# A change to a kernel

A Trainium2 kernel in raw Bass for eight cores. Each change is traced through the code before it is run; then its result is given, and at the end why.

## The inputs

From the reference program:

~~~python
kernel_name = 'mk_perceiver_d2_seqx_r4_91d9c7'
~~~

The reference program's inputs, by name, type and shape, before any split over the cores:

~~~text
x: float32 [4, 64, 1024]
ctx_4096: float32 [4, 1024, 1024]
L0_xattn_x1_scale: float32 [1]
L0_xattn_x1_zp: float32 [1]
L0_xattn_x2_scale: float32 [1]
L0_xattn_x2_zp: float32 [1]
L0_attn_w_qkv: float32 [1536, 1024]
L0_attn_w_o: float32 [1024, 1024]
L0_ffn_weight: float32 [1024, 1024]
L0_ffn_bias: float32 [1024]
L0_ffn_gate_w: float32 [8, 1024]
L0_ffn_in_channel_scale: float32 [8, 1024]
L0_ffn_out_channel_scale: float32 [8, 1024]
L1_xattn_Wq: float32 [1024, 4096]
L1_xattn_Wk: float32 [1024, 512]
L1_xattn_Wv: float32 [1024, 512]
L1_xattn_Wo: float32 [4096, 1024]
L1_attn_w_qkv: float32 [6144, 1024]
L1_attn_w_dense: float32 [1024, 4096]
L1_ffn_gate_qweight: int32 [128, 2752]
L1_ffn_gate_scales: float32 [8, 2752]
L1_ffn_gate_qzeros: int32 [8, 344]
L1_ffn_gate_g_idx: int32 [1024]
L1_ffn_up_qweight: int32 [128, 2752]
L1_ffn_up_scales: float32 [8, 2752]
L1_ffn_up_qzeros: int32 [8, 344]
L1_ffn_up_g_idx: int32 [1024]
L1_ffn_down_qweight: int32 [344, 1024]
L1_ffn_down_scales: float32 [21, 1024]
L1_ffn_down_qzeros: int32 [21, 128]
L1_ffn_down_g_idx: int32 [2752]
~~~

## The kernel

This version passes the check below. Parts that the changes do not touch are left out, as marked.

~~~python
from contextlib import ExitStack
import numpy as np
import concourse.bass as bass
from concourse import mybir
F32 = mybir.dt.float32
BF16 = mybir.dt.bfloat16
I32 = mybir.dt.int32
U8 = mybir.dt.uint8
ALU = mybir.AluOpType
ACT = mybir.ActivationFunctionType
AX = mybir.AxisListType.X
CORES = 8
P = 128
B, S, D = 4, 64, 1024
HALF = D // 2
KT = D // P
# ... lines 17 to 24 left out
KTX = NKX // P + 1
UNITS = HX // 2
SCX = float(HDX) ** -0.5
H1, KV1, HD1 = 32, 8, 128
INTER, PACK = 2752, 8
RI = INTER // PACK
RB = [(0, 128), (128, 128), (256, RI - 256)]
IQ = INTER // 4
PIECES = [(0, 512), (512, IQ - 512)]
S3W = IQ + PIECES[1][1]
GROUPS = 8, INTER // 128
ND = 24
NS = 288
SOWN = S // 2
# ... lines 39 to 41 left out
FIRST, USE_NO, SPLIT_CHUNKS = {}, {}, []
# ... lines 43 to 68 left out
def build(nc, a, y_d):
    with ExitStack() as ctx:
# ... lines 71 to 74 left out
        V, A, M, G = nc.vector, nc.scalar, nc.tensor, nc.gpsimd
        x = sb("x", [P, HALF], F32)
        ln = sb("ln", [P, HALF], F32)
        xT = sb("xT", [P, KT, S], F32)
        xTh = sb("xT_hi", [P, KT, S], BF16)
        xTl = sb("xT_lo", [P, KT, S], BF16)
        ident = sb("ident", [P, P], F32)
        identh = sb("ident_bf16", [P, P], BF16)
        swap = sb("swap", [P, P], F32)
        own = sb("own", [P, S], F32)
# ... lines 85 to 107 left out
        def bank(i, n=1):
            return ps[:, i:i + n, :].rearrange("p b c -> p (b c)")
        def half(h):
            return slice(64 * h, 64 * h + 64)
        w_in = sems(" ".join(f"w_in{i}" for i in range(NF)))
        w_first = sems("w_first0 w_first1")
        split_hi_done, split_lo_done, w_used = sems("split_hi_done split_lo_done w_used")
# ... lines 115 to 121 left out
        def natural_chunk(name, c, kts, lhs, out, first, last):
# ... lines 123 to 128 left out
            ins.then_inc(w_used, 1)
# ... lines 130 to 140 left out
        def ln_swap(k):
            M.wait_ge(ln_stat, k + 1)
            M.matmul(bank(SWAP_BANK[k])[:, 0:6], swap[:], stats[:, 0:6], start=True, stop=True,
                     skip_group_check=True).then_inc(ln_swapped, 1)
# ... lines 145 to 148 left out
        def ln_root(k):
            A.wait_ge(ln_var, k + 1)
            A.activation(std, mean_var[:, 1:2], ACT.Sqrt, bias=epsc).then_inc(ln_std, 1)
        def ln_finish(k):
            V.wait_ge(ln_std, k + 1)
            dchain(V.reciprocal(rstd, std))
            V.tensor_scalar(ln[:], x[:], mean_var[:, 0:1], rstd, ALU.subtract, ALU.mult).then_inc(ln_rows, 1)
# ... lines 156 to 165 left out
        def turn_scalar(n):
            A.wait_ge(tr_done, 2 * n + 1)
            A.copy(blocks_of(xT[:], 0, 2), turned(bank(TURN_BANKS[n][0]), 2)).then_inc(tr_act, 1)
        def turn_vector(n):
            V.wait_ge(tr_done, 2 * n + 2)
            V.tensor_copy(blocks_of(xT[:], 2, 2), turned(bank(TURN_BANKS[n][1]), 2)).then_inc(tr_dve, 1)
# ... lines 172 to 195 left out
        def split_hi(name, i, halves=(0, 1)):
# ... lines 197 to 199 left out
            for h in halves:
# ... lines 201 to 205 left out
                A.copy(split_target(name, i)[0][:, c], slot(g)[:, c]).then_inc(split_hi_done, 1)
# ... lines 207 to 240 left out
        def kv_scalar(n):
            A.wait_ge(kv_done, n + 1)
            A.copy(*kv_target(n, 0)).then_inc(kv_hi, 1)
        def kv_vector(n):
            V.wait_ge(kv_hi, n + 1)
            dst, src = kv_target(n, 1)
            V.tensor_tensor(dst, src, kv_target(n, 0)[0], ALU.subtract).then_inc(kv_lo, 1)
# ... lines 248 to 277 left out
        qx = [c3(HX * S).rearrange("p (h t) -> p h t", h=HX) for _ in range(2)]
        qrow3 = [c3(HALF, F32) for _ in range(2)]
# ... lines 280 to 282 left out
        qw = ca5(2 * INTER, I32).rearrange("p (m n) -> p m n", m=2)
        hot = ca5(2 * PACK * P)
        assert ca5.at <= 2 * KT * D
        ca3 = Carve(region_a, ca5.at * 2)
        probx = [ca3(NKX, F32) for _ in range(2)]
        at_hot3 = ca3.at
        pTx = [ca3(KTX * P).rearrange("p (t c) -> p t c", t=KTX) for _ in range(2)]
        orow = [ca3(P, F32) for _ in range(2)]
# ... lines 291 to 293 left out
        mx, nmax, den, rden = (column(2) for _ in range(4))
        esum = column(4).rearrange("p (u c) -> p u c", u=2)
        mx_lat = column(UNITS)
# ... lines 297 to 306 left out
        qrow1 = [c4(HALF, F32) for _ in range(2)]
        krow1 = c4(HALF, F32)
        qT1 = [c4(8 * S, F32).rearrange("p (h t) -> p h t", h=8) for _ in range(2)]
# ... lines 310 to 312 left out
        prob1 = [c4(4 * S, F32).rearrange("p (i c) -> p i c", i=4) for _ in range(2)]
        pT1 = [c4(2 * P, F32).rearrange("p (i c) -> p i c", i=2) for _ in range(2)]
# ... lines 315 to 319 left out
        WD_BANK = 4
# ... lines 321 to 327 left out
        codes = [ca6(INTER, I32) for _ in range(2)]
        sz = cc6(INTER, F32)
        hotT = cc6((2 * PACK + ND) * 32, F32).rearrange("p (c g) -> p c g", g=32)
        szd = cc6(D, F32)
        szd3 = szd.rearrange("p (c j) -> p c j", j=PACK)
        zd = cc6(D // PACK, I32)
        assert cc6.at * 2 <= FFN_C
        cb6 = Carve(region_b)
        qd = cb6(3 * D, I32).rearrange("p (r n) -> p r n", r=3)
        assert cb6.at * 2 <= AT_V1
        hrow, sil = cb6(IQ, F32), cb6(IQ, F32)
        hT = cb6(6 * P, F32).rearrange("p (n c) -> p n c", c=P)
        xs_sb, hs_sb = cb6(SOWN, F32), cb6(SOWN, F32)
        codes_d = [cb6(D, I32) for _ in range(2)]
# ... lines 342 to 344 left out
        n_tables = 2 * PACK + ND
        hot3 = Carve(region_a, at_hot3 * 2)(n_tables * P)
        gT, iota = sb("gT", [P, n_tables], I32), sb("iota", [P, 32], F32)
        spread_of, level = sb("spread_of", [P, 96], F32), column(4)
        gTf, gTn = column(n_tables), column(n_tables)
        qw_in, qd_in, part_in_a, part_in_b, part_step, ffn_in = sems("qw_in qd_in part_in_a part_in_b part_step ffn_in")
        identh_set, hot3_set, hot_done, hot_act, s3_set, zeros_set, rows_set = sems(
            "identh_set hot3_set hot_done hot_act s3_set zeros_set rows_set")
        xj_done, xj_act, xj_dve, xs_done, xs_ready, scale_spread, code_kept, scale_kept, weight_vec, weight_pool, unpacked, gu_used = sems(
            "xj_done xj_act xj_dve xs_done xs_ready scale_spread code_kept scale_kept weight_vec weight_pool unpacked gu_used")
        sil_done, h_done, ht_done, ht_act, ht_dve, hs_done, hs_ready, y_done, y_ready, out_done = sems(
            "sil_done h_done ht_done ht_act ht_dve hs_done hs_ready y_done y_ready out_done")
        UNIT_ITEMS = [(e + 2 * b, m, q) for m in range(2) for e in range(2) for b in range(4) for q in range(3)]
# ... lines 358 to 366 stand in the diff
            return ring[:, g, o:o + 1024]
        def w_pair(i):
            return w_slot(i).rearrange("p (h n) -> p h n", h=2)
# ... lines 370 to 382 stand in the diff
        def vecs_below(i):
            return i - pools_below(i)
        def made(eng, i):
            if i in POOL_NO:
                eng.wait_ge(weight_pool, POOL_NO[i] + 1)
# ... lines 388 to 400 stand in the diff
            j, rb = DOWN_ITEMS[i - NP]
            code = codes_d[(i - NP) // 4 % 2][0:RB[rb][1]].bitcast(U8)
            return w_pair(i)[0:RB[rb][1]], code.rearrange("p (h n e) -> p h n e", h=2, e=4)[:, :, :, j // 2]
        def scale_of(i):
            pair = ps[:, expand_bank(i):expand_bank(i) + 2, :]
            if i < NP and i % 3 == 2:
                return pair[:, :, 0:2 * PIECES[1][1]].rearrange("p b (i n) -> p b i n", i=2)
            return pair if i < NP else pair[0:RB[DOWN_ITEMS[i - NP][1]][1]]
        def pool_rows(i):
            return P if i < NP else RB[DOWN_ITEMS[i - NP][1]][1]
# ... lines 411 to 417 stand in the diff
            j, rb = DOWN_ITEMS[u]
            return 3 * j + rb, RB[rb][1], j % 2 * 3 + rb, j // 2
        HOT_TURNS = n_tables // 4
        HOT_BANK = 4
        def first_table(i):
            return 4 * i
        def tables_after(c):
            return [c - 4] if 4 <= c < 4 + HOT_TURNS else []
        def hot_target(i):
            t = first_table(i)
            return (hot, hotd)[t >= 2 * PACK][:, (t - 2 * PACK if t >= 2 * PACK else t) * P:][:, 0:512]
        block = ctx.enter_context(nc.Block())
        @block.sync
        def _(sp):
            def load(g):
                if g >= NF:
# ... lines 434 to 436 left out
                    else:
                        sp.wait_ge(w_used, USE_NO[before])
                sp.dma_start(slot(g), a["stream"][g]).then_inc(w_in[g % NF], 16)
            for g, h in FIRST_HALVES:
                c = slice(h * CH // 2, (h + 1) * CH // 2)
                sp.dma_start(slot(g)[:, c], a["stream"][g][:, c]).then_inc(w_in[g] if h else w_first[g], 16)
            sp.dma_start(x[:], a["x"]).then_inc(x_in, 16)
            for dst, src in ((ident[:], "ident"), (swap[:], "swap"), (par, "small")):
                sp.dma_start(dst, a[src]).then_inc(const_in, 16)
            for g in range(2, FIRST["q0"]):
                load(g)
            for dst, src in ((mask[:], "mask"), (rope.rearrange("p a c -> p (a c)"), "rope"), (blockmask, "blockmask"),
                             (bias, "bias"), (scales0[0:8], "scales0"), (gate0.rearrange("p k e -> p (k e)"), "gate0"),
                             (own[:], "own"), (iota[:], "iota"), (gT[:], "g_rows"), (spread_of[:], "spread_of"),
                             (level, "level")):
                sp.dma_start(dst, a[src]).then_inc(small_in, 16)
            for g in range(FIRST["q0"], FIRST["k1"] + NF):
                load(g)
            sp.wait_ge(x_new, 4)
            for m in range(2):
                sp.dma_start(sz[group_rows(m)], a["s_gu"][m]).then_inc(ffn_in, 16)
                sp.dma_start(zc[group_rows(m)], a["z_gu"][m]).then_inc(ffn_in, 16)
            for dst, src in ((szd[0:32], a["s_d"]), (zd[0:32], a["z_d"])):
                sp.dma_start(dst, src).then_inc(ffn_in, 16)
# ... lines 461 to 463 left out
            for dst, src in ((qd[:, 0:2], a["qd"][0:256].rearrange("(r p) n -> p r n", p=P)),
                             (qd[0:RI - 256, 2], a["qd"][256:RI])):
                sp.dma_start(dst, src).then_inc(qd_in, 16)
# ... lines 467 to 470 left out
        def _(_g):
            G.memset(epsc, EPS).then_inc(pads_set, 1)
            G.memset(vblk.rearrange("p j c -> p (j c)"), 0.0).then_inc(pads_set, 1)
            G.wait_ge(const_in, 48)
            G.tensor_copy(identh[:], ident[:]).then_inc(identh_set, 1)
            s3_all = s3.rearrange("p m n -> p (m n)")
            parts = [(src, c, min(NS, width - c)) for src, width in (("s3_gu", 2 * S3W), ("s3_d", HALF))
                     for c in range(0, width, NS)]
            def fetch(i):
                src, c, n = parts[i]
                G.dma_start(s_in_f[i % 2][:, 0:n], a[src][:, c:c + n]).then_inc((part_in_a, part_in_b)[i % 2], 16)
            step = Chain(G, part_step)
            G.wait_ge(small_in, SMALL)
            G.wait_ge(x_new, 3)
            fetch(0)
            for i, (src, c, n) in enumerate(parts):
                if i + 1 < len(parts):
                    fetch(i + 1)
                if i == 2:
                    G.wait_ge(kv_done, 16)
                    G.dma_start(qw, a["qw"]).then_inc(qw_in, 16)
                G.wait_ge((part_in_a, part_in_b)[i % 2], 16 * (i // 2 + 1))
                f, rest = s_in_f[i % 2][:, 0:n], s_rest[:, 0:n]
                dst = (s3_all if src == "s3_gu" else s3d)[:, c:c + n]
                d = int(src == "s3_d")
                second, third = level[:, d:d + 1], level[:, 2 + d:3 + d]
                step(G.tensor_scalar(dst, f, second, None, ALU.mult))
                step(G.tensor_tensor(rest, f, dst, ALU.subtract))
                step(G.tensor_scalar(dst, rest, third, None, ALU.mult))
                step(G.tensor_tensor(rest, rest, dst, ALU.subtract))
# ... lines 501 to 507 stand in the diff
                rows = pool_rows(i)
                G.tensor_tensor(w_slot(i)[0:rows], code_sb[n % 2][0:rows], scale_sb[n % 2][0:rows], ALU.mult
                                ).then_inc(weight_pool, 1)
        @block.tensor
        def _(_m):
            for k in range(KT):
                M.wait_ge(split_lo_done, SPLIT_AT[FIRST["kvx"] + k // 2, k % 2])
                for n in range(4):
                    ins = kv_steps(n, (k,))
                    if k == KT - 1:
# ... lines 518 to 534 left out
            weights("q0", bank(2), xT_of)
# ... lines 536 to 538 left out
            for b in range(4):
                ins = M.transpose(bank(0)[:, b * P:(b + 1) * P], qrow0[:, b * P:(b + 1) * P], ident[:])
            ins.then_inc(qk_turned, 1)
            M.wait_ge(rot_done, 2)
            for j in range(KV0):
                ins = M.transpose(bank(1 if j < 4 else 4)[:, j % 4 * S:(j % 4 + 1) * S], krow0[0:S, j * P:(j + 1) * P],
                                  ident[0:S, 0:S])
# ... lines 546 to 551 left out
            for b in range(4):
                for h in range(2):
                    ins = M.matmul(bank(2, 2)[half(h), b * 256:(b + 1) * 256], qT0[:, b * P + h * S:b * P + (h + 1) * S],
                                   kblk[:, 4 * h + b].rearrange("p h c -> p (h c)"), start=True, stop=True,
                                   skip_group_check=True)
# ... lines 557 to 560 left out
            for i in range(8):
                ins = M.transpose(bank(i // 4)[:, i % 4 * P:(i % 4 + 1) * P],
                                  prob0[:, 2 * i:2 * i + 2, :].rearrange("p h c -> p (h c)"), ident[:])
# ... lines 564 to 568 left out
            for h in range(2):
                for i in range(8):
                    j, o = 4 * h + i // 2, i % 2
                    ins = M.matmul(bank(2 + h)[half(o), j % 4 * S:(j % 4 + 1) * S], vblk[:, j, :], pT0[:, i, h * S:(h + 1) * S],
                                   start=True, stop=True, skip_group_check=True)
# ... lines 574 to 586 left out
            for k in range(KT):
                for h in range(2):
                    ins = M.matmul(bank(1)[half(h), 0:8], xT_of(k), gate0[:, k, :], start=(k == 0), stop=(k == KT - 1),
                                   skip_group_check=True)
# ... lines 591 to 593 left out
            M.transpose(bank(0)[0:8, 0:P], route, ident[:]).then_inc(routeT_done, 1)
# ... lines 595 to 631 left out
            def scores(n):
                for q in range(2):
                    for pi, (a_, w) in enumerate(PAIRS):
                        ins = M.matmul(bank(2 * (n % 2) + q), qx[a_][:, 2 * n:2 * n + 2, :].rearrange("p h t -> p (h t)"),
                                       kx[w][:, n // 4, q * 512:(q + 1) * 512], start=(pi == 0), stop=(pi == 2),
                                       skip_group_check=True)
# ... lines 638 to 675 left out
            def turn_out(n):
# ... lines 677 to 679 left out
                M.transpose(out_block, orow[n % 2], ident[:]).then_inc(ot_done, 1)
# ... lines 681 to 686 left out
            for n in range(UNITS):
# ... lines 688 to 701 left out
                for kt in range(KTX):
                    rows = 64 if kt == KTX - 1 else P
                    for pi, (a_, w) in enumerate(PAIRS):
                        ins = M.matmul(pv_block, pTx[a_][0:rows, kt, :], vx[w][0:rows, kt, (n // 4) * P:(n // 4 + 1) * P],
                                       start=(kt == 0 and pi == 0), stop=(kt == KTX - 1 and pi == 2),
                                       skip_group_check=True)
# ... lines 708 to 718 left out
            for i in range(4):
                ins = M.transpose(bank(5)[:, i * P:(i + 1) * P], krow1[:, i * P:(i + 1) * P], ident[:])
            ins.then_inc(trk1_done, 1)
            def turn_tables(i):
# ... lines 723 to 725 left out
                for t in range(4):
                    table = first_table(i) + t
                    ins = M.matmul(bank(HOT_BANK)[:, t * P:(t + 1) * P], hot3[:, table * P:(table + 1) * P],
                                   identh[:], start=True, stop=True, skip_group_check=True)
# ... lines 730 to 736 left out
            def turn_queries1(b):
# ... lines 738 to 741 left out
                for i in range(4):
                    ins = M.transpose(bank(5)[:, i * P:(i + 1) * P], qrow1[b % 2][:, i * P:(i + 1) * P], ident[:])
                ins.then_inc(trq1_done, 1)
            def scores1(b):
                M.wait_ge(qT1_ready, b + 1)
                for i in range(4):
                    ins = M.matmul(bank(6 + b % 2)[:, i * S:(i + 1) * S],
                                   qT1[b % 2][:, 2 * i:2 * i + 2, :].rearrange("p h t -> p (h t)"),
                                   kT1[:, 2 * b + i // 2, :], start=True, stop=True, skip_group_check=True)
                ins.then_inc(sc_done1, 1)
            def turn_probs1(b):
                M.wait_ge(probs1, b + 1)
                for i in range(2):
                    ins = M.transpose(bank(6 + b % 2)[:, 256 + i * P:256 + (i + 1) * P],
                                      prob1[b % 2][:, 2 * i:2 * i + 2, :].rearrange("p h c -> p (h c)"), ident[:])
                ins.then_inc(pt_done1, 1)
            def values1(b):
# ... lines 759 to 762 left out
                for i in range(4):
                    o = i % 2
                    ins = M.matmul(bank(o)[:, i // 2 * P:(i // 2 + 1) * P], v1[half(o), 2 * b + i // 2, :],
                                   pT1[b % 2][half(o), i // 2, :], start=True, stop=True, skip_group_check=True)
                ins.then_inc(av_done1, 1)
            def dense(c0, n):
                for c in range(c0, c0 + n):
# ... lines 770 to 772 left out
                    natural_chunk("wd1", c, 2, lambda k: att1[:, k, :], bank(WD_BANK), c == 0, c == 15)
# ... lines 774 to 780 left out
                scores1(b)
                if b < 3:
                    queries1(b + 1, 2, 2)
                else:
                    dense(2, 5)
                turn_probs1(b)
                if b < 3:
                    turn_queries1(b + 1)
                values1(b)
            def expand(i):
# ... lines 791 to 798 stand in the diff
                    M.wait_ge(weight_vec, VEC_NO[i] - 1)
                b = expand_bank(i)
                if i < NP:
                    j, m, q = UNIT_ITEMS[i]
                    table = slice((m * PACK + j) * P, (m * PACK + j + 1) * P)
                    for part in range(2 if q == 2 else 1):
                        w = PIECES[q // 2][1]
                        c0 = (PIECES[1][0] if q == 2 else 0) + part * w
                        for h in range(2):
                            r = slice(64 * (q % 2) + 32 * h, 64 * (q % 2) + 32 * h + 3 * GROUPS[0])
                            ins = M.matmul(bank(b + h)[:, part * w:(part + 1) * w], hot[r, table], s3[r, m, c0:c0 + w],
                                           start=True, stop=True, skip_group_check=True)
                else:
                    t, rows, _, _ = down_tile(i - NP)
                    for h in range(2):
                        r = slice(64 * h, 64 * h + 3 * GROUPS[1])
# ... lines 815 to 820 stand in the diff
            M.wait_ge(att1_ready, 8)
            for c in range(8, 16):
# ... lines 823 to 833 stand in the diff
                    ins.then_inc(xj_done, 1)
            for i in range(NW - 2, NW):
                expand(i)
            M.wait_ge(xj_act, 1)
            M.wait_ge(xj_dve, 1)
# ... lines 839 to 845 stand in the diff
            def zero_products(m, q):
                q0, w = PIECES[q]
                M.wait_ge(xs_ready, 2)
                M.wait_ge(zeros_set, 3)
                for c in range(4):
                    M.matmul(gu_bank(m, q)[tile(c), 0:w], xs_sb[group_rows(m), :],
# ... lines 852 to 858 stand in the diff
                if q == 0:
                    continue
# ... lines 861 to 866 stand in the diff
                    zero_products(m, q - 1)
                for c in range(4):
                    w = w_four(t)[:, c % 2, c // 2] if q == 2 else w_pair(t - 1 + c // 2)[:, c % 2]
                    ins = M.matmul(gu_bank(m, q - 1)[tile(c), 0:w.shape[1]], xT[:, j, 0:SOWN], w, start=(j == 0),
                                   stop=(j == PACK - 1), skip_group_check=True)
                ins.then_inc(gu_used, 3 - q)
            for i in range(expanded, NP + EARLY):
                expand(i)
            for n in range(6):
# ... lines 876 to 893 stand in the diff
                               start=(u == 0), stop=(u == ND - 1), skip_group_check=True)
# ... lines 895 to 901 stand in the diff
                for d in range(4):
                    M.matmul(down_block[tile(d)], hT[0:rows, n, tile(c)],
                             w_slot(NP + u)[0:rows, d * 256:(d + 1) * 256], start=False, stop=False, skip_group_check=True)
            M.wait_ge(hs_ready, 1)
            for d in range(4):
                ins = M.matmul(down_block[tile(d)], hs_sb[0:32, :], szd[0:32, d * 256:(d + 1) * 256],
                               start=False, stop=True, skip_group_check=True)
            ins.then_inc(y_done, 1)
        @block.scalar
        def _(_a):
# ... lines 912 to 922 left out
            ln_root(0)
# ... lines 924 to 931 left out
            ln_root(1)
# ... lines 933 to 935 left out
            A.wait_ge(w_used, used("kv0", 2))
            for h in range(2):
                A.copy(vblk[half(h), :, h * HD0:(h + 1) * HD0],
# ... lines 939 to 941 left out
            A.copy(qT0, bank(0)).then_inc(q_act, 1)
# ... lines 943 to 954 left out
            A.copy(pT0[:, 0:4, :], bank(0).rearrange("p (i c) -> p i c", i=4)).then_inc(pt_act0, 1)
            A.wait_ge(av_done0, 1)
            A.copy(xT[:, 0:4, :], bank(2)[:, 0:256].rearrange("p (j c) -> p j c", j=4)).then_inc(av_act0, 1)
            kv_scalar(10)
            ln_root(2)
# ... lines 960 to 965 left out
            A.copy(oscale, bank(2)).then_inc(oscale_kept, 1)
            turn_scalar(3)
            kv_scalar(13)
            ln_root(3)
# ... lines 970 to 973 left out
            A.copy(xTh[:], xT[:]).then_inc(xh_done, 1)
            def query_rows(b):
                A.wait_ge(w_used, used("wq", 4 * b + 4))
                if b >= 2:
                    A.wait_ge(trq_done, b - 1)
                A.copy(qrow3[b % 2], bank(2 + b % 2)).then_inc(qrow_done, 1)
            def queries_hi(b):
                A.wait_ge(trq_done, b + 1)
                A.copy(blocks_of(qx[0][:, 8 * b:8 * b + 8, :], 0, 4), turned(bank(TURN_QX[b]), 4)).then_inc(qx_hi, 1)
            def latents_kept(h):
                A.wait_ge(lat_done, h + 1)
                A.copy(lat[:, 8 * h:8 * h + 8, :], bank(4).rearrange("p (n c) -> p n c", c=S)).then_inc(lat_kept, 1)
            query_rows(0)
            A.wait_ge(latkv_done, 1)
            A.copy(vx[0][0:S, KTX - 1, :], bank(4)[0:S]).then_inc(latv_hi, 1)
            A.copy(krow3[64:128], bank(4)[64:128]).then_inc(krow_ready, 1)
# ... lines 990 to 993 left out
            A.copy(kx[0][:, :, C:NKX], bank(5)[:, 0:KVX * S].rearrange("p (h c) -> p h c", h=KVX)).then_inc(latk_hi, 1)
# ... lines 995 to 1001 left out
            def out_columns(n):
                A.wait_ge(ot_done, n + 1)
                A.copy(ox[:, 2 * n:2 * n + 2, :], out_block.rearrange("p (h t) -> p h t", h=2)).then_inc(ox_done, 1)
# ... lines 1005 to 1014 left out
            for n in range(UNITS):
                for q in range(3):
                    A.wait_ge(px_done, 3 * n + q + 1)
                    k = 1 if q == 2 else 4
                    rows = 64 if q == 2 else P
                    if q == 2 and n >= 1:
                        out_columns(n - 1)
                    A.copy(pTx[0][0:rows, 4 * q:4 * q + k, :], key_block(q).rearrange("p (k c) -> p k c", k=k)
# ... lines 1023 to 1026 left out
            ln_root(4)
            turn_scalar(5)
            A.wait_ge(w_used, used("k1", 4))
            A.copy(krow1, bank(0)).then_inc(krow1_ready, 1)
            A.wait_ge(w_used, used("v1", 4))
            for o in range(2):
                A.copy(v1[half(o), 0:4, :], bank(1)[half(0)].rearrange("p (i c) -> p i c", i=4)).then_inc(v1_ready, 1)
            A.wait_ge(trk1_done, 1)
            A.copy(blocks_of(kT1, 0, 4), turned(bank(5), 4)).then_inc(kT1_ready, 1)
            def query_rows1(b):
                A.wait_ge(w_used, used("q1", 4 * b + 4))
                A.copy(qrow1[b % 2], bank(2 + b % 2)).then_inc(qrow1_ready, 1)
            def tables_kept(c):
                for i in tables_after(c):
                    A.wait_ge(hot_done, i + 1)
                    A.copy(hot_target(i), bank(HOT_BANK)).then_inc(hot_act, 1)
            def query_columns1(b):
                A.wait_ge(trq1_done, b + 1)
                A.copy(blocks_of(qT1[b % 2], 0, 4), turned(bank(5), 4)).then_inc(qT1_ready, 1)
            query_rows1(0)
            query_columns1(0)
            for b in range(4):
                tables_kept(4 * b + 4)
                tables_kept(4 * b + 5)
                A.wait_ge(sm_in1, b + 1)
                A.activation(prob1[b % 2], prob1[b % 2], ACT.Exp).then_inc(sm_exp1, 1)
                tables_kept(4 * b + 6)
                tables_kept(4 * b + 7)
                if b < 3:
                    query_rows1(b + 1)
                A.wait_ge(pt_done1, b + 1)
                A.copy(pT1[b % 2], bank(6 + b % 2)[:, 256:512].rearrange("p (i c) -> p i c", i=2)).then_inc(pT1_ready, 1)
                if b < 3:
                    query_columns1(b + 1)
                A.wait_ge(av_done1, b + 1)
# ... lines 1062 to 1070 stand in the diff
                if n >= 2:
                    A.wait_ge(weight_pool, n - 1)
                A.copy(code_sb[n % 2][0:pool_rows(i)].rearrange("p (b n) -> p b n", b=2), operands(i)[1]).then_inc(code_kept, 1)
            def keep_scale(i):
# ... lines 1075 to 1088 stand in the diff
            A.copy(ln[:, 0:256], down_block).then_inc(y_ready, 1)
        @block.vector
        def _(_v):
            split_lo("ctxT", 0, (0,))
            split_lo("kvx", 0)
            split_lo("ctxT", 0, (1,))
            V.wait_ge(x_in, 16)
            ln_stats(0)
            V.wait_ge(const_in, 48)
            dchain.mark(V.reciprocal(rcp1, par[:, 0:1]))
            dchain.mark(V.reciprocal(rcp2, par[:, 2:3]))
            V.tensor_tensor(ss, par[:, 0:1], par[:, 2:3], ALU.mult).then_inc(par_ready, 1)
# ... lines 1101 to 1107 left out
            dchain(V.tensor_scalar(ln[:], ln[:], rcp1, par[:, 1:2], ALU.mult, ALU.add))
# ... lines 1109 to 1124 left out
            V.wait_ge(w_used, used("ctx", 4))
            V.scalar_tensor_tensor(out=x[:], in0=bank(1), scalar=ss, in1=x[:], op0=ALU.mult, op1=ALU.add
# ... lines 1127 to 1135 left out
            def rotated(src, dst, rot, n, out, repeats):
                src, dst, rot = (t.rearrange("p (h c) -> p h c", c=HD0) for t in (src, dst, rot))
                f = HD0 // 2
                p = src.shape[0]
                dchain.mark(V.tensor_tensor(dst, src, rope[0:p, 0:1, :].to_broadcast([p, n, HD0]), ALU.mult))
                dchain.mark(V.tensor_tensor(rot[:, :, 0:f], src[:, :, f:HD0], rope[0:p, 1:2, 0:f].to_broadcast([p, n, f]),
                                            ALU.mult))
                dchain(V.tensor_tensor(rot[:, :, f:HD0], src[:, :, 0:f], rope[0:p, 1:2, f:HD0].to_broadcast([p, n, f]),
                                       ALU.mult))
                V.tensor_tensor(out.rearrange("p (h r c) -> p h r c", h=n, r=repeats),
                                dst.unsqueeze(2).to_broadcast([p, n, repeats, HD0]),
# ... lines 1147 to 1152 left out
            for lo, hi, n_groups in ((0, 2 * PACK, GROUPS[0]), (2 * PACK, n_tables, GROUPS[1])):
                g, below = gTf[:, lo:hi], gTn[:, lo:hi]
                dchain(V.tensor_scalar(below, g, 0.0, float(n_groups), ALU.is_lt, ALU.mult))
                dchain(V.tensor_tensor(g, g, below, ALU.add))
                dchain(V.tensor_scalar(g, g, 0.0, float(n_groups - 1), ALU.max, ALU.min))
            V.wait_ge(w_used, used("q0", 4))
            rotated(bank(2), qrow0, qrot0, 16, qrow0, 1)
            V.wait_ge(w_used, used("kv0", 2))
# ... lines 1161 to 1163 left out
            for i in range(4):
                V.tensor_scalar(kblk[:, 4:8, i, :], bank(4)[:, 0:256].rearrange("p (j c) -> p j c", j=4),
                                blockmask[:, i:i + 1], None, ALU.mult).then_inc(k_dve, 1)
            kv_vector(7)
            def softmax(scores, prob, n, scale, done, arrived, exp_sem, ready, count):
                m, t = sm_max[:, 0:n], sm_sum[:, 0:n]
                V.wait_ge(done, count)
                dchain(V.scalar_tensor_tensor(out=prob, in0=scores.rearrange("p (h c) -> p h c", c=S), scalar=scale,
                                              in1=mask[:].unsqueeze(1).to_broadcast([P, n, S]), op0=ALU.mult, op1=ALU.add))
# ... lines 1173 to 1177 left out
                V.tensor_tensor(prob, prob, t.unsqueeze(2).to_broadcast([P, n, S]), ALU.mult).then_inc(ready, 1)
# ... lines 1179 to 1184 left out
            V.tensor_copy(xT[:, 4:8, :], bank(3)[:, 0:256].rearrange("p (j c) -> p j c", j=4)).then_inc(av_dve0, 1)
# ... lines 1186 to 1193 left out
            def residual(n, out, count):
                V.wait_ge(w_used, count)
# ... lines 1196 to 1214 left out
            V.tensor_scalar(route, route, rt_sum, None, ALU.mult).then_inc(route_ready, 1)
# ... lines 1216 to 1220 left out
            V.tensor_tensor(ln[:], ln[:], bank(1), ALU.mult).then_inc(scaled, 1)
# ... lines 1222 to 1224 left out
            V.wait_ge(w_used, used("sign", 4))
# ... lines 1226 to 1235 left out
            V.tensor_tensor(xTl[:], xT[:], xTh[:], ALU.subtract).then_inc(xl_done, 1)
# ... lines 1237 to 1248 left out
            def latents_top(h):
                V.wait_ge(lat_kept, h + 1)
                V.tensor_reduce(mx_lat[:, 8 * h:8 * h + 8], lat[:, 8 * h:8 * h + 8, :], AX, ALU.max).then_inc(lat_max, 1)
# ... lines 1252 to 1255 left out
            def negated(n):
                s = n % 2
                V.wait_ge(mx_step, n + 1)
                V.tensor_scalar(nmax[:, s:s + 1], mx[:, s:s + 1], mx_lat[:, n:n + 1], -SCX, ALU.max, ALU.mult
# ... lines 1260 to 1270 left out
            for n in range(UNITS):
                s = n % 2
                for q in range(3):
                    V.wait_ge(px_hi, 3 * n + q + 1)
                    k = 1 if q == 2 else 4
                    rows = 64 if q == 2 else P
                    V.tensor_tensor(pTx[1][0:rows, 4 * q:4 * q + k, :], key_block(q).rearrange("p (k c) -> p k c", k=k),
                                    pTx[0][0:rows, 4 * q:4 * q + k, :], ALU.subtract).then_inc(px_lo, 1)
# ... lines 1279 to 1286 left out
                V.tensor_scalar(orow[s], pv_block, rden[:, s:s + 1], None, ALU.mult).then_inc(o_ready, 1)
# ... lines 1288 to 1292 left out
            for t0, t1, n, c0 in ((0, 2 * PACK, 32, 0), (2 * PACK, n_tables, 64, 32)):
                shape = [P, t1 - t0, P // n, n]
                V.tensor_tensor(hot3[:, t0 * P:t1 * P].rearrange("p (c k g) -> p c k g", c=t1 - t0, g=n),
                                gTf[:, t0:t1].unsqueeze(2).unsqueeze(3).to_broadcast(shape),
                                spread_of[:, c0:c0 + n].unsqueeze(1).unsqueeze(1).to_broadcast(shape), ALU.is_equal
                                ).then_inc(hot3_set, 1)
            def zero_points(src, dst, rows, n):
                V.wait_ge(ffn_in, 96)
                z = codes[0][rows, 0:n]
                for j in range(PACK):
                    dchain(V.tensor_scalar(z, src[rows, 0:n], 4 * j, 15, ALU.logical_shift_right, ALU.bitwise_and))
                    s = dst[rows, j * RI:(j + 1) * RI] if dst is sz else dst[rows, :, j]
                    dchain(V.scalar_tensor_tensor(out=s, in0=z, scalar=1.0, in1=s, op0=ALU.add, op1=ALU.mult))
                V.engine_nop().then_inc(zeros_set, 1)
            V.wait_ge(w_used, used("v1", 4))
            for o in range(2):
                V.tensor_copy(v1[half(o), 4:8, :], bank(1)[half(1)].rearrange("p (i c) -> p i c", i=4)).then_inc(v1_ready, 1)
            for b in range(4):
                if b >= 2:
                    V.wait_ge(pt_done1, b - 1)
                softmax(bank(6 + b % 2)[:, 0:256], prob1[b % 2], 4, float(HD1) ** -0.5, sc_done1, sm_in1, sm_exp1, probs1, b + 1)
                if b == 0:
                    group_of_row(hotT, 32).then_inc(rows_set, 1)
                elif b < 3:
                    zero_points(zc, sz, group_rows(b - 1), RI)
                else:
# ... lines 1319 to 1346 stand in the diff
                if i < NW:
                    V.wait_ge(w_used, USE_NO[LAST + i // 2])
                elif i - NW < NP:
# ... lines 1350 to 1357 stand in the diff
                    weights_of(i)
                done[0] += n
            make(NW - 4)
            residual(5, bank(WD_BANK), used("wd1", 16))
            ln_stats(5)
            ln_moments(5)
# ... lines 1364 to 1384 stand in the diff
def permuted(w):
    g, n = w.shape
    return np.ascontiguousarray(w.reshape(g, n // PACK, PACK).transpose(0, 2, 1).reshape(g, n))
def rows_of(w, rows):
    out = np.zeros((rows, w.shape[1]), w.dtype)
    out[0:w.shape[0]] = w
    return out
def bands(tall, columns):
    out = np.zeros((P, max(sum(c.shape[1] for c in cols) for cols in columns)), np.float32)
    for r, cols in enumerate(columns):
        s = np.concatenate(cols, 1)
        for part in range(3):
            out[tall * r + s.shape[0] * part:tall * r + s.shape[0] * (part + 1), 0:s.shape[1]] = s
    return out
def gate_up_bands(s):
    (_, w0), (q1, w1) = PIECES
    first, second = ([s[:, c * IQ + q0:c * IQ + q0 + w] for c in range(4)] for q0, w in ((0, w0), (q1, w1)))
    return bands(32, [[first[0], second[0], second[2]], [first[1], second[1], second[3]], [first[2]], [first[3]]])
def stream_of(f, b):
    def natural(w, kts=2):
        k, n = w.shape
        return list(w.reshape(k // (P * kts), kts, P, n).transpose(0, 2, 1, 3).reshape(-1, P, kts * n))
    def blocks(w):
        return [c for i in range(w.shape[1] // D) for c in natural(w[:, i * D:(i + 1) * D])]
# ... lines 1409 to 1413 left out
    parts = {
        "kvx": natural(np.concatenate([f["L1_xattn_Wk"], f["L1_xattn_Wv"]], 1)),
        "ctx": natural(context),
        "q0": natural(w0[:, 0:D]), "kv0": natural(w0[:, D:], 4), "wo0": natural(f["L0_attn_w_o"].T),
# ... lines 1418 to 1423 left out
    return np.ascontiguousarray(np.stack([c for name, _ in STREAM for c in parts[name]]))
def halves(rows):
    return np.ascontiguousarray(rows.reshape(S, 2, HALF).transpose(1, 0, 2).reshape(P, HALF))
def shared_of(f):
# ... lines 1428 to 1432 left out
    rows, keys = np.arange(P), np.arange(S)
    gd = np.zeros((PACK, 3 * P), np.int32)
    gd[:, 0:RI] = f["L1_ffn_down_g_idx"].reshape(RI, PACK).T
    g = np.concatenate([f["L1_ffn_gate_g_idx"].reshape(P, PACK).T.reshape(-1),
                        f["L1_ffn_up_g_idx"].reshape(P, PACK).T.reshape(-1), gd.reshape(-1)])
    return {
        "ident": np.eye(P, dtype=np.float32),
        "swap": np.eye(P, dtype=np.float32)[(rows + S) % P],
        "small": c(np.broadcast_to(np.concatenate([f["L0_xattn_x1_scale"], f["L0_xattn_x1_zp"],
                                                   f["L0_xattn_x2_scale"], f["L0_xattn_x2_zp"]]), (P, 4))),
        "mask": np.where(keys[None, :] <= (rows % S)[:, None], 0.0, -3.0e38).astype(np.float32),
        "rope": c(np.concatenate([rope, rope], 0)),
        "blockmask": (rows[:, None] // HD0 == np.arange(4)[None, :]).astype(np.float32),
# ... lines 1446 to 1453 left out
        "level": np.stack([part >= k for k in (1, 2) for part in (rows % 32 // 8, rows % 64 // 21)], 1).astype(np.float32),
        "s_gu": np.stack([permuted(f["L1_ffn_gate_scales"]), permuted(f["L1_ffn_up_scales"])]),
        "z_gu": np.stack([f["L1_ffn_gate_qzeros"], f["L1_ffn_up_qzeros"]]),
        "qw": c(np.stack([permuted(f["L1_ffn_gate_qweight"]), permuted(f["L1_ffn_up_qweight"])], 1)),
    }
def inputs_of_cores(inputs):
# ... lines 1460 to 1464 left out
    shared |= {"s_d": rows_of(s, 32), "s3_d": bands(64, [[s[:, 0:HALF]], [s[:, HALF:D]]]),
               "z_d": rows_of(f["L1_ffn_down_qzeros"], 32), "qd": c(f["L1_ffn_down_qweight"])}
    own = []
    for h in range(2):
        mine = SOWN * h + np.arange(SOWN)
        own.append({"own": np.eye(P, dtype=np.float32)[:, np.concatenate([mine, S + mine])].copy()})
    return [shared | batches[core // 2] | own[core % 2] for core in range(CORES)]
# ... lines 1472 to 1484 left out
~~~

## The check

Each version is built for the chip and then run in the instruction-level simulator with its race detector on. The run must end, and the outputs must be finite and agree with the reference within bounds. A version can fail by a data race, a semaphore race, a deadlock, NaN or inf, wrong values, a read of memory that it has not written, or a refusal by the build. The simulator fills memory that was never written with NaN and refuses most reads of bytes that still belong to an earlier tile.

## Change 1, to the kernel above

~~~diff
--- before.py
+++ after.py
@@ -358,9 +358,8 @@
         DOWN_ITEMS = [(e + 2 * b, rb) for e in range(2) for rb in range(3) for b in range(4)]
         NP, NI = len(UNIT_ITEMS), len(UNIT_ITEMS) + ND
         NW = 2 * NF
-        XS_BANK = 4
-        down_block, hs_block = bank(5)[:, 256:512], bank(4)[0:32, 0:SOWN]
-        LEAD, EARLY = 2, 4
+        xs_block, down_block, hs_block = bank(5)[:, 256:256 + SOWN], bank(3)[:, 256:512], bank(2)[0:32, 0:SOWN]
+        LEAD, EARLY = 3, 5
         LAST = CHUNKS - NF
         def w_slot(i):
             g, o = (LAST + i % NW // 2) % NF, i % 2 * 1024
@@ -370,13 +369,14 @@
         def w_four(i):
             w = PIECES[1][1]
             return w_slot(i)[:, 0:4 * w].rearrange("p (b i n) -> p b i n", b=2, i=2)
-        POOL_UNITS = [i for i in range(NW, NI - 3) if i % 3 == 0]
+        POOL_FIRST = 12
+        POOL_UNITS = [i for i in range(POOL_FIRST, NI - 3) if i % 3 == 0]
         POOL_NO = {i: n for n, i in enumerate(POOL_UNITS)}
         VEC_NO = {i: n for n, i in enumerate(i for i in range(NI) if i not in POOL_NO)}
-        GATE_FREE = 36
+        GATE_FREE = 39
         def expand_bank(i):
             if i in POOL_NO:
-                return 4 if i < GATE_FREE else 2
+                return 2 if i < GATE_FREE else 4
             return 6 if VEC_NO[i] % 2 == 0 else 0
         def pools_below(i):
             return sum(k < i for k in POOL_UNITS)
@@ -388,13 +388,11 @@
             else:
                 eng.wait_ge(weight_vec, VEC_NO[i] + 1)
         def unpackings(i):
-            return 3 * (i // 12) + min(i % 12, 2) + 1 if i < NP else NP // 4 + (i - NP) // 4 + 1
-        def fresh(i):
-            return i % 12 < 3 if i < NP else (i - NP) % 4 == 0
+            return 2 * UNIT_ITEMS[i][1] + 2 if i < NP else 4 + (i - NP) // 4 + 1
         def operands(i):
             if i < NP:
                 j, m, q = UNIT_ITEMS[i]
-                (q0, w), code = PIECES[q // 2], codes[i // 12 % 2].bitcast(U8)
+                (q0, w), code = PIECES[q // 2], (codes[m] if j % 2 else qw[:, m, :]).bitcast(U8)
                 if q < 2:
                     return w_pair(i), code.rearrange("p (c n e) -> p c n e", c=4, e=4)[:, 2 * q:2 * q + 2, q0:q0 + w, j // 2]
                 return w_four(i), code.rearrange("p (i b n e) -> p b i n e", i=2, b=2, e=4)[:, :, :, q0:q0 + w, j // 2]
@@ -411,7 +409,7 @@
         def group_rows(m):
             return slice(64 * m, 64 * m + GROUPS[0])
         def gu_bank(m, q):
-            return bank(((2, 3), (4, 5))[m][q])
+            return bank(((4, 5), (2, 3))[m][q])
         def tile(c):
             return slice(SOWN * c, SOWN * (c + 1))
         def down_tile(u):
@@ -501,7 +499,9 @@
                 step(G.tensor_scalar(dst, rest, 1.0, None, ALU.mult))
             G.engine_nop().then_inc(s3_set, 1)
             for n, i in enumerate(POOL_UNITS):
-                if i - NW < NP:
+                if i < NW:
+                    G.wait_ge(w_used, USE_NO[LAST + i // 2])
+                elif i - NW < NP:
                     G.wait_ge(gu_used, i - NW + 1)
                 G.wait_ge(code_kept, n + 1)
                 G.wait_ge(scale_kept, n + 1)
@@ -791,8 +791,6 @@
                 if i in POOL_NO:
                     if POOL_NO[i] >= 1:
                         M.wait_ge(scale_kept, POOL_NO[i])
-                    else:
-                        M.wait_ge(xs_ready, 2)
                     if i == GATE_FREE:
                         M.wait_ge(sil_done, 2)
                 elif VEC_NO[i] >= 2:
@@ -815,6 +813,9 @@
                         ins = M.matmul(bank(b + h)[0:rows, :], hotd[r, t * P:t * P + rows], s3d[r, :], start=True, stop=True,
                                        skip_group_check=True)
                 ins.then_inc(scale_spread, 1)
+            def keep_warm(out, n):
+                for _ in range(n):
+                    M.matmul(out, identh[:], hot[:, 0:out.shape[1]], start=True, stop=True, skip_group_check=True)
             dense(7, 1)
             M.wait_ge(hot_act, HOT_TURNS)
             M.wait_ge(s3_set, 1)
@@ -823,11 +824,13 @@
                 dense(c, 1)
                 for i in range(2 * (c - 8), 2 * (c - 7)):
                     expand(i)
+            keep_warm(bank(5)[:, 256:512], 7)
             ln_swap(5)
+            keep_warm(bank(WD_BANK)[:, 0:256], 13)
             M.wait_ge(ln_rows, 6)
             for j in range(PACK):
                 for h in range(2):
-                    ins = M.matmul(bank(2 + j // 4)[half(h), j % 4 * SOWN:(j % 4 + 1) * SOWN],
+                    ins = M.matmul(bank(4 + j // 4)[half(h), j % 4 * SOWN:(j % 4 + 1) * SOWN],
                                    ln[half(h), :].rearrange("p (r j) -> p j r", j=PACK)[:, j, :],
                                    own[half(h), tile(h)], start=True, stop=True, skip_group_check=True)
                 if j % 4 == 3:
@@ -839,7 +842,7 @@
             M.wait_ge(rows_set, 1)
             for m in range(2):
                 for j in range(PACK):
-                    ins = M.matmul(bank(XS_BANK)[group_rows(m), 0:SOWN], hotT[:, m * PACK + j, 0:8], xT[:, j, 0:SOWN],
+                    ins = M.matmul(xs_block[group_rows(m)], hotT[:, m * PACK + j, 0:8], xT[:, j, 0:SOWN],
                                    start=(j == 0), stop=(j == PACK - 1), skip_group_check=True)
             ins.then_inc(xs_done, 1)
             expanded = NW
@@ -852,7 +855,7 @@
                              sz[group_rows(m), c * IQ + q0:c * IQ + q0 + w], start=False, stop=False,
                              skip_group_check=True)
             for t in range(NP):
-                while expanded < min(NP + EARLY, max(NW + 3 * t // 4, t + LEAD)):
+                while expanded < min(NP + EARLY, max(NW + 2 + 3 * t // 4, t + LEAD)):
                     expand(expanded)
                     expanded += 1
                 j, m, q = UNIT_ITEMS[t]
@@ -861,6 +864,8 @@
                 if q == 1:
                     made(M, t - 1)
                 made(M, t)
+                if t == 2:
+                    M.wait_ge(xs_ready, 2)
                 if t == NP // 2 + 1:
                     M.wait_ge(scale_kept, pools_below(GATE_FREE))
                 if t % 24 in (13, 17):
@@ -876,18 +881,18 @@
                 jl, (r0, rows) = n // 3, RB[n % 3]
                 end = jl * RI + r0 + rows
                 M.wait_ge(h_done, 2 if n >= 4 or end > PIECES[1][0] else 1)
-                ins = M.transpose(bank(4 + n // 4)[0:rows, n % 4 * P:(n % 4 + 1) * P], hrow[:, end - rows:end], ident[:])
+                ins = M.transpose(bank(2 + n // 4)[0:rows, n % 4 * P:(n % 4 + 1) * P], hrow[:, end - rows:end], ident[:])
                 if n in (3, 5):
                     ins.then_inc(ht_done, 1)
-            for c in range(4):
-                M.matmul(down_block[tile(c)], own[:, tile(c // 2)], x[:, c % 2 * 256:(c % 2 + 1) * 256],
-                         start=True, stop=False, skip_group_check=True)
             expanded = NP + EARLY
             for i in range(expanded, expanded + 2):
                 expand(i)
             expanded += 2
             M.wait_ge(ht_act, 1)
             M.wait_ge(ht_dve, 1)
+            for c in range(4):
+                M.matmul(down_block[tile(c)], own[:, tile(c // 2)], x[:, c % 2 * 256:(c % 2 + 1) * 256],
+                         start=True, stop=False, skip_group_check=True)
             for u in range(ND):
                 t, rows, n, c = down_tile(u)
                 ins = M.matmul(hs_block, hotT[0:rows, 2 * PACK + t, :], hT[0:rows, n, tile(c)],
@@ -895,7 +900,7 @@
             ins.then_inc(hs_done, 1)
             for u in range(ND):
                 _, rows, n, c = down_tile(u)
-                while expanded < min(NI, NP + u + LEAD):
+                while expanded < min(NI, NP + max(EARLY + 2 + 3 * u // 4, u + LEAD)):
                     expand(expanded)
                     expanded += 1
                 made(M, NP + u)
@@ -1062,9 +1067,6 @@
                 for o in range(2):
                     heads = att1[:, 8 * b:8 * b + 8, :].rearrange("p (i o e) t -> p o i (e t)", o=2, e=2)[:, o]
                     A.copy(heads, bank(o)[:, 0:256].rearrange("p (i c) -> p i c", i=2)).then_inc(att1_ready, 1)
-            ln_root(5)
-            A.wait_ge(xj_done, 1)
-            A.copy(xT[:, 0:4, 0:SOWN], bank(2)[:, 0:P].rearrange("p (j t) -> p j t", j=4)).then_inc(xj_act, 1)
             def keep_codes(i):
                 n = POOL_NO[i]
                 A.wait_ge(unpacked, unpackings(i))
@@ -1075,14 +1077,21 @@
                 n = POOL_NO[i]
                 A.wait_ge(scale_spread, i + 1)
                 A.copy(scale_sb[n % 2][0:pool_rows(i)].rearrange("p (b n) -> p b n", b=2), scale_of(i)).then_inc(scale_kept, 1)
-            for i in POOL_UNITS:
+            for i in POOL_UNITS[0:2]:
+                keep_codes(i)
+                keep_scale(i)
+            ln_root(5)
+            A.wait_ge(xj_done, 1)
+            A.copy(xT[:, 0:4, 0:SOWN], bank(4)[:, 0:P].rearrange("p (j t) -> p j t", j=4)).then_inc(xj_act, 1)
+            A.activation(mx_lat[:, 0:1], mx_lat[:, 0:1], ACT.Silu)
+            for i in POOL_UNITS[2:]:
                 if i == GATE_FREE:
                     for q, (q0, w) in enumerate(PIECES):
                         A.wait_ge(gu_used, NP // 2 - 1 + q)
                         A.activation(sil[:, q0:q0 + w], gu_bank(0, q)[:, 0:w], ACT.Silu).then_inc(sil_done, 1)
                 if i == NP + EARLY + 2:
                     A.wait_ge(ht_done, 1)
-                    A.copy(hT[:, 0:4, :], bank(4).rearrange("p (n c) -> p n c", n=4)).then_inc(ht_act, 1)
+                    A.copy(hT[:, 0:4, :], bank(2).rearrange("p (n c) -> p n c", n=4)).then_inc(ht_act, 1)
                 keep_codes(i)
                 keep_scale(i)
             A.wait_ge(y_done, 1)
@@ -1319,28 +1328,23 @@
                     zero_points(zd, szd3, slice(0, 32), D // PACK)
             V.wait_ge(hot_done, HOT_TURNS)
             V.wait_ge(qw_in, 16)
-            unpack_end = [0] * 4
+            for m in range(2):
+                V.tensor_scalar(codes[m], qw[:, m, :], 4, 0x0F0F0F0F, ALU.logical_shift_right, ALU.bitwise_and
+                                ).then_inc(unpacked, 1)
+                V.wait_ge(unpacked, 2 * m + 1)
+                V.tensor_scalar(qw[:, m, :], qw[:, m, :], 0, 0x0F0F0F0F, ALU.logical_shift_right, ALU.bitwise_and
+                                ).then_inc(unpacked, 1)
             def weights_of(i):
-                if i < NP:
-                    _, m, q = UNIT_ITEMS[i]
-                    b, buf, rows = i // 12 % 2, codes[i // 12 % 2], P
-                    quarters, (q0, w) = slice(2 * q, 2 * q + 2) if q < 2 else slice(0, 4), PIECES[q // 2]
-                    dst, src = (t.rearrange("p (c n) -> p c n", c=4)[:, quarters, q0:q0 + w] for t in (buf, qw[:, m, :]))
-                    shift = 4 * (UNIT_ITEMS[i][0] % 2)
-                else:
-                    (j, rb), b = DOWN_ITEMS[i - NP], 2 + (i - NP) // 4 % 2
-                    rows, shift = RB[rb][1], 4 * (j % 2)
-                    dst, src = codes_d[b - 2][0:rows], qd[0:rows, rb, :]
-                if i == NP:
+                u = i - NP
+                if u == 0:
                     V.wait_ge(qd_in, 32)
-                if fresh(i):
-                    if unpack_end[b]:
-                        V.wait_ge(weight_vec, vecs_below(unpack_end[b]))
-                        if pools_below(unpack_end[b]):
-                            V.wait_ge(code_kept, pools_below(unpack_end[b]))
-                    V.tensor_scalar(dst, src, shift, 0x0F0F0F0F, ALU.logical_shift_right, ALU.bitwise_and
-                                    ).then_inc(unpacked, 1)
-                unpack_end[b] = i + 1
+                if u >= 0 and u % 4 == 0:
+                    (j, rb), buf = DOWN_ITEMS[u], codes_d[u // 4 % 2]
+                    if u >= 8:
+                        V.wait_ge(weight_vec, vecs_below(i - 4))
+                        V.wait_ge(code_kept, pools_below(i - 4))
+                    V.tensor_scalar(buf[0:RB[rb][1]], qd[0:RB[rb][1], rb, :], 4 * (j % 2), 0x0F0F0F0F,
+                                    ALU.logical_shift_right, ALU.bitwise_and).then_inc(unpacked, 1)
                 if i in POOL_NO:
                     return
                 V.wait_ge(unpacked, unpackings(i))
@@ -1350,8 +1354,7 @@
                     V.wait_ge(gu_used, i - NW + 1)
                 V.wait_ge(scale_spread, i + 1)
                 out, code = operands(i)
-                V.tensor_tensor(out, code, scale_of(i), ALU.mult
-                                ).then_inc(weight_vec, 1)
+                V.tensor_tensor(out, code, scale_of(i), ALU.mult).then_inc(weight_vec, 1)
             done = [0]
             def make(n):
                 for i in range(done[0], done[0] + n):
@@ -1364,21 +1367,20 @@
             ln_finish(5)
             make(1)
             V.wait_ge(xj_done, 2)
-            V.tensor_copy(xT[:, 4:8, 0:SOWN], bank(3)[:, 0:P].rearrange("p (j t) -> p j t", j=4)).then_inc(xj_dve, 1)
+            V.tensor_copy(xT[:, 4:8, 0:SOWN], bank(5)[:, 0:P].rearrange("p (j t) -> p j t", j=4)).then_inc(xj_dve, 1)
             make(NW - done[0])
             V.wait_ge(xs_done, 1)
             for m in range(2):
-                V.tensor_scalar(xs_sb[group_rows(m)], bank(XS_BANK)[group_rows(m), 0:SOWN], -1.0, None, ALU.mult
+                V.tensor_scalar(xs_sb[group_rows(m)], xs_block[group_rows(m)], -1.0, None, ALU.mult
                                 ).then_inc(xs_ready, 1)
             make(NP - done[0] + EARLY)
             for q, (q0, w) in enumerate(PIECES):
                 V.wait_ge(sil_done, q + 1)
                 V.wait_ge(gu_used, NP - 1 + q)
                 V.tensor_tensor(hrow[:, q0:q0 + w], sil[:, q0:q0 + w], gu_bank(1, q)[:, 0:w], ALU.mult).then_inc(h_done, 1)
-            make(1)
             V.wait_ge(ht_done, 2)
-            V.tensor_copy(hT[:, 4:6, :], bank(5)[:, 0:2 * P].rearrange("p (n c) -> p n c", n=2)).then_inc(ht_dve, 1)
-            make(1)
+            V.tensor_copy(hT[:, 4:6, :], bank(3)[:, 0:2 * P].rearrange("p (n c) -> p n c", n=2)).then_inc(ht_dve, 1)
+            make(2)
             V.wait_ge(hs_done, 1)
             V.tensor_scalar(hs_sb[0:32], hs_block, -1.0, None, ALU.mult).then_inc(hs_ready, 1)
             make(NI - done[0])
~~~

### Trace

1. Hunks in order.
 - PSUM layout: `xs_block` is bank 5 cols 256:288, `down_block` bank 3, `hs_block` bank 2; `LEAD, EARLY = 3, 5`.
 - Pool units start at 12 instead of NW; `GATE_FREE = 39`; Pool scale banks are 2/3, then 4/5.
 - `unpackings`, `operands`: codes come from `codes[m]` (odd j) or `qw[:, m]` (even j); `fresh` is gone.
 - `gu_bank`: gate in 4/5, up in 2/3.
 - Pool queue: a `w_used` wait for i < NW.
 - PE: `xs_ready` wait moved from the first Pool expand to t == 2; new `keep_warm`; xj into 4/5; a deeper expand schedule; hT transposes into 2/3; residual matmuls after `ht_act`, `ht_dve`.
 - Scalar: two Pool units before `ln_root(5)`; a Silu warm-up; xj and hT bank numbers.
 - Vector: whole unpack up front, in place for the low nibbles; down-unpack waits; one `make(1)` removed, then `make(2)`.

2. Constants. `UNIT_ITEMS` has 2·2·4·3 = 48 entries, so NP = 48, and NI = 72. The PE expands 0..15 inside c = 8..15 and then `range(NW - 2, NW)`; a gapless sequence gives NW = 18. `POOL_UNITS` is the multiples of 3 in 12..68: 12, 15, ..., 66, which is 19 units. All are independent of NW.

3. Unpack. For m = 0, `codes[0]` gets the high nibbles (unpacked 1), V waits for 1, and `qw[:, 0]` is masked in place (2). For m = 1 the values are 3 and 4. `unpackings` gives 2 and 4 for the two halves, so Vector and Scalar readers both wait for the masked data. Odd j reads byte j//2 of the shifted word and even j reads it from the masked word, as shift `4 * (j % 2)` did. Input, output and mask are int32 bitwise on SBUF, which the Vector engine takes as raw bits. The placement of `codes[1]` (`ca6`) is left out, so its earlier write cannot be judged against neighbours.

4. Early Pool units. Does unit 12 write a ring slot still in use? G has `G.wait_ge(w_used, USE_NO[LAST + i // 2])`, the same guard V uses for i < NW. `expand(12)` writes banks 2/3, last used by query rows; those were copied before `att1_ready` reached 8, for which the PE waits. `expand(15)` waits `scale_kept` 1. Scalar handles 12 and 15 ahead of `ln_root(5)`; V needs nothing from Scalar to make its units of 0..13, so residual 5 is reached. No cycle here.

5. `keep_warm`. The operands `identh` and `hot` are bf16 (`hot` by the carve's default, as its use with bf16 suggests), output [128, 256] fp32, one bank. `hot` is complete after `M.wait_ge(hot_act, HOT_TURNS)`. Seven go to bank 5, where no reader remains after the L1 transposes. Thirteen go to bank 4 after `ln_swap(5)`, whose wait on `ln_stat` 6 comes after the residual that reads bank 4. `SWAP_BANK[5]` is left out; nothing printed puts it in bank 4.

6. xj and xs. Scalar copies bank 4 after `xj_done` 1 while the PE writes bank 5; V copies bank 5 after 2. The xs matmuls wait `xj_act` and `xj_dve`, then write bank 5. Gate products: t = 1 writes bank 4, already drained; t = 2 writes bank 5, where V reads `xs_block`. `if t == 2: M.wait_ge(xs_ready, 2)` precedes it. `zero_products` (t = 13, 17) also waits. V reaches the xs copy after unit 17, and `expand(18)`, `expand(19)`, `expand(20)` need only `scale_kept` 2 and `weight_vec` 15 and 16, which V reaches before it. This closes.

7. Expand schedule. At t = 25 the bound is max(18+2+18, 28) = 38, so unit 36 has been expanded before `M.wait_ge(scale_kept, 9)`; units 12..36 step 3 are 9. Up's banks 2/3 are then drained. `expand(39)` comes at t = 27 and waits `sil_done` 2; Scalar waits `gu_used` 23 and 24, reached after t = 22 (+2) and t = 23 (+1). At t = 44 the bound reaches 53 = NP + EARLY. V needs `gu_used` about 33 there, so the PE has already passed it.

8. Down unpack. u = 0 and 4 fill `codes_d[0]` and `[1]` with unpacked 5 and 6; `unpackings(52)` = 4 + 1 + 1 = 6. At u = 8, V waits for `vecs_below(52)` and `pools_below(52)`, covering the units 48..51 that used buffer 0.

9. hT hand-over. The PE transposes n = 0..3 into bank 2 and 4, 5 into bank 3, incrementing `ht_done` at n = 3 and 5. It then expands 53 and 54 and executes `M.wait_ge(ht_act, 1)`. Who increments `ht_act`? Only Scalar: `if i == NP + EARLY + 2:` inside `for i in POOL_UNITS[2:]`. That line is unchanged, but EARLY changed. Before: 48 + 4 + 2 = 54, a multiple of 3 and in the list. Now: 48 + 5 + 2 = 55. The list goes 51, 54, 57. The test is never true, so the wait and the copy into `hT[:, 0:4, :]` with its increment are never emitted.

10. Could another line raise `ht_act`? Scalar's tail from the attention loop to `A.copy(ln[:, 0:256], down_block)` is printed whole and has no other. V's copy raises `ht_dve` only. Hence the PE stops at `ht_act` 1 with value 0.

11. The rest of the stall. V copies bank 3, makes 53, then waits `hs_done`, which the PE signals only after `ht_act`. Scalar finishes 54, then at 57 waits unpacked 7, raised by V at u = 8 after `hs_done`. G waits for `code_kept`. No engine can move, and no schedule avoids it.

12. Does the path up to there fail sooner? `expand(54)` waits `scale_kept` 14 (unit 51 kept), available. `h_done` 2 needs V through unit 52 and `sil`, both reachable. The Silu warm-up on `mx_lat` reads earlier-written finite maxima, and its result is not read later in the printed lines. No certain earlier fault appears. The possible ones, the hidden placement of `codes[1]` and the hidden `SWAP_BANK[5]`, rest on unseen lines.

13. Weighing: the missing `ht_act` increment is certain on every schedule; the banks and unpack orders otherwise close. The forecast is a hang at the PE's `ht_act` wait.

Verdict before the run: it deadlocks (chance of passing: 3 in 100).

### Result

The version deadlocked.

~~~text
DeadlockException: Deadlock detected!
simulate(): machine quiescent with 6 timeline(s) still parked — deadlock:
  Core 0: PE is stuck at I-3175 (EventSemaphore, just before kernel.py:894): ht_act (Sem232) is 0 and must be >= 1. Nothing found on this core adds to it.
  Core 0: SP is stuck at I-267 (DMACopy, kernel.py:466): y_ready (Sem237) is 0 and must be >= 1. ACT I-3883 (TensorCopy, kernel.py:1098) would add 1, but comes 12 instructions after I-3863, where ACT is stuck.
  Core 0: PL is stuck at I-438 (EventSemaphore, just before kernel.py:509): code_kept (Sem223) is 15 and must be >= 16. ACT I-3864 (TensorCopy, kernel.py:1075) would add 1, but comes 1 instruction after I-3863, where ACT is stuck; 3 more instructions would add to it.
  Core 0: DVE is stuck at I-4766 (TensorScalarPtr, kernel.py:1385): hs_done (Sem234) is 0 and must be >= 1. PE I-3203 (Matmult, kernel.py:898) would add 1, but comes 28 instructions after I-3175, where PE is stuck.
  Core 0: ACT is stuck at I-3863 (EventSemaphore, just before kernel.py:1075): unpacked (Sem227) is 6 and must be >= 7. DVE I-4773 (TensorScalarPtr, kernel.py:1346) would add 1, but comes 4 instructions after I-4766, where DVE is stuck; 3 more instructions would add to it.
~~~

## Trying a fix

Step 9 already found it: PE's `ht_act` (0, must be 1) has no adder because `EARLY = 5` makes the copy's test 55, never a Pool unit. ACT's `unpacked` 6 of 7, PL's `code_kept` 15 of 16 and DVE's `hs_done` 0 follow as steps 10 and 11 describe. The copy must be issued by unit 57; 54 keeps its old place.

~~~diff
--- before.py
+++ after.py
@@ -1090,5 +1090,5 @@
                         A.wait_ge(gu_used, NP // 2 - 1 + q)
                         A.activation(sil[:, q0:q0 + w], gu_bank(0, q)[:, 0:w], ACT.Silu).then_inc(sil_done, 1)
-                if i == NP + EARLY + 2:
+                if i == NP + EARLY + 1:
                     A.wait_ge(ht_done, 1)
                     A.copy(hT[:, 0:4, :], bank(2).rearrange("p (n c) -> p n c", n=4)).then_inc(ht_act, 1)
~~~

The test becomes 54, which is in `POOL_UNITS[2:]`. Its copy needs only `ht_done` 1, for which Vector must finish unit 52, and no wait there needs unit 54 kept. The tail then runs for the first time: `hs_block` and `down_block` follow the copies out of banks 2 and 3, and `expand(57)` finds `scale_kept` 15. The remaining risk is a hidden race or wrong values in the reused banks and code buffers. Chance of passing: 87 in 100.

The patched version passed the check.

The pass confirms the one-line repair: 54 is in `POOL_UNITS[2:]`, so the copy and its increment exist again. That cures the deadlock, adds no wait beyond those of the change, and gives up no part of it. The patched version was not run on a chip. The test still depends on `NP + EARLY + 1` being a Pool unit, and `if i == GATE_FREE:` depends in the same way on 39 being a Pool unit.

## Why change 1 failed

The rule that decides the case is that a wait needs an increment that is actually emitted. It comes from the code and the message. Before the change, EARLY 4 made the equality test name a Pool unit, and that coincidence alone protected these lines.

A chip would hang too (not run): the Trainium skill's page on debugging hangs lists unsatisfiable semaphore waits as a cause.

The trace in hindsight. The forecast of the trace was right, and by the real cause: steps 9, 10 and 11 decided it and hold.

Step 7 has one loose number, off by one: "V needs `gu_used` about 33 there". `expand(52)` has VEC_NO 38 and waits for `weight_vec` 37, so the last unit needed is 49, and 49 - 18 + 1 = 32. PE has issued 44 by then (t = 43 has q = 1 and adds 2), so the conclusion stands.

Step 3 (placement of `codes[1]`) and step 5 (bf16 `hot`, `SWAP_BANK[5]`) rested on left-out lines. The patched version keeps those lines, and its pass settles these doubts for the simulator. No second fault showed.

To carry over. When a constant such as EARLY changes, re-evaluate every equality test on a loop variable built from it against the list actually looped over, and confirm that the wait's increment is still emitted.
